# Pre-norm attention followed by a top-two mixture-of-experts feed-forward layer

A Trainium2 kernel in raw Bass, and a series of changes to it. Each change is traced through the code, then its result is given.

The kernel normalises `x`, applies attention inside each of `B = 4` batches, adds the result to `res`, normalises again, routes each row to two of eight experts and sums the experts' outputs. The assertions fix `BT = 8` and `NT = 32`, and `run_steps` gives each compute engine 32 software-pipelined steps: 12 unrolled, 16 in a `Fori` loop and 4 unrolled. In step `u`, PE turns the probabilities of tile `u`, attends tile `u - 1` and transposes `h2` of tile `u - 2`, while Scalar, Vector and Pool work on neighbouring tiles. Most per-tile buffers, and the two banks of `av_ps`, have two halves chosen by tile parity. Each engine runs its own program, and only the counts of named semaphores order one engine against another.

## The inputs

The reference program's inputs, by name, type and shape:

~~~text
L0_attn_x: float32 [4, 1024, 128]
L0_attn_w_lhs: float32 [1, 1, 128]
L0_attn_w_rhs: float32 [1, 1, 128]
L0_ffn_router_w: float32 [8, 128]
L0_ffn_w_fc: float32 [8, 128, 512]
L0_ffn_b_fc: float32 [8, 512]
L0_ffn_w_proj: float32 [8, 512, 128]
L0_ffn_b_proj: float32 [8, 128]
~~~

## The kernel

This version passes the check below. Parts that the changes do not touch are left out, as marked.

~~~python
from contextlib import ExitStack
import concourse.bass as bass
from concourse import mybir
P = 128
F32 = mybir.dt.float32
F32R = mybir.dt.float32r
F16 = mybir.dt.float16
U32 = mybir.dt.uint32
I32 = mybir.dt.int32
ALU = mybir.AluOpType
ACT = mybir.ActivationFunctionType
AX_X = mybir.AxisListType.X
RMAX = bass.bass_isa.ReduceOp.max
EPS = 1e-5
TOP = 2.0 ** 14
def preln_attention_moe(nc, x, w_lhs, w_rhs, router_wT, w_fc, b_fc, w_proj, b_proj, out):
    NT = x.shape[1]
    D = x.shape[2]
    E = router_wT.shape[1]
    HID = w_fc.shape[2]
    HC = HID // P
    B = 4
    BT = NT // B
    S = BT * P
    N = NT * P
    K = 2
    ROW = D + 2
    H = 2
    W = H * P
    NB = 8
    NTILES = -(-((K * N + E * (W - 1)) // W) // NB) * NB
    EARLY = ((K * (N - S) - E * (W - 1)) // W) // NB * NB
    assert EARLY == 2 * NB
    NH = 4
    slots = nc.dram_tensor("slots", [E * N, ROW], F32, kind="Internal").ap()
    SPARE = K * N + E * W
    results = nc.dram_tensor("results", [SPARE + NTILES * W, D], F32, kind="Internal").ap()
    assert D == P and NT % (B * 8) == 0 and E == 8
    with ExitStack() as ctx:
        def sb(name, shape, dt):
            return ctx.enter_context(nc.sbuf_tensor(name, shape, dt))
        def sem(name):
            return ctx.enter_context(nc.semaphore(name))
# ... lines 44 to 47 left out
        hT_lo = sb("hT_lo", [P, NT * P], F32R)
        q_hi = sb("q_hi", [P, 2, P], F32R)
        q_lo = sb("q_lo", [P, 2, P], F32R)
        prob = sb("prob", [P, 2, S], F32)
        h_tile = prob[:, :, :].rearrange("p a (t d) -> p a t d", d=D)
        prob_hi = sb("prob_hi", [P, 2, S], F16)
        prob_lo = sb("prob_lo", [P, 2, S], F16)
        probT_hi = sb("probT_hi", [P, 2, S], F16)
        probT_lo = sb("probT_lo", [P, 2, S], F16)
        neg_max = sb("neg_max", [P, 2], F32)
        row_sum = sb("row_sum", [P, NT], F32)
        inv_sum = sb("inv_sum", [P, 2], F32)
        w_d = sb("w_d", [P, 3], F32)
        ident = sb("ident", [P, P], F32)
        ident16 = sb("ident16", [P, P], F16)
        stats = sb("stats", [P, 2, BT, 6], F32)
        moments = sb("moments", [P, 2, BT, 2], F32)
        var_eps = sb("var_eps", [P, 2, BT], F32)
        rstd = sb("rstd", [P, 2, BT], F32)
        stats2 = sb("stats2", [P, 2, 6], F32)
        moments2 = sb("moments2", [P, 2, 2], F32)
        var2 = sb("var2", [P, 2, 1], F32)
        rstd2 = sb("rstd2", [P, 2, 1], F32)
        minus_half = sb("minus_half", [P, NT], F32)
        h2 = sb("h2", [P, 2, D], F32)
        h2_parts = hT[:, :].bitcast(F16).rearrange("p (t d) -> p t d", d=2 * D)
        h2T = sb("h2T", [P, 2, P], F32)
        raw_fc = sb("raw_fc", [P, E * HID], F32)
        raw_proj = sb("raw_proj", [P, E * HID], F32)
        wfc_hi = sb("wfc_hi", [P, E, HID], F16)
        wfc_lo = sb("wfc_lo", [P, E, HID], F16)
        wpr = sb("wpr", [P, E, HC, 2 * D], F16)
        bfc = sb("bfc", [P, E, HC], F32)
        bpr = sb("bpr", [P, E, D], F32)
        rwT = sb("rwT", [P, E], F32)
# ... lines 83 to 146 left out
        bank = [ctx.enter_context(nc.psum_tensor(f"bank{i}", [P, 512], F32)) for i in range(2)]
        sc_ps = ctx.enter_context(nc.psum_tensor("sc_ps", [P, 4, 512], F32))
        av_ps = ctx.enter_context(nc.psum_tensor("av_ps", [P, 2, 512], F32))
# ... lines 150 to 180 left out
        scored = sem("scored")
        max_made = sem("max_made")
        prob_made = sem("prob_made")
        phi_made = sem("phi_made")
        plo_made = sem("plo_made")
        hi_turned = sem("hi_turned")
        lo_turned = sem("lo_turned")
        pThi_made = sem("pThi_made")
        pTlo_made = sem("pTlo_made")
        attended = sem("attended")
        inv_made = sem("inv_made")
        att_made = sem("att_made")
        ln2_stats = sem("ln2_stats")
        ln2_moments = sem("ln2_moments")
        ln2_var = sem("ln2_var")
        ln2_rstd = sem("ln2_rstd")
        h2_made = sem("h2_made")
        h2hi_made = sem("h2hi_made")
        h2lo_made = sem("h2lo_made")
        h2_turned = sem("h2_turned")
        h2T_made = sem("h2T_made")
        routed = sem("routed")
        logits_out = sem("logits_out")
        gap_made = sem("gap_made")
        waited_apart = sem("waited_apart")
        peak_made = sem("peak_made")
        peaks_made = sem("peaks_made")
        dve_chain = sem("dve_chain")
        route_chain = sem("route_chain")
# ... lines 210 to 235 left out
        def par(u):
            return u % 2 if isinstance(u, int) else None
        N_CONSTS = 17
        block = ctx.enter_context(nc.Block())
        LAG = BT + 4
        assert NT - LAG == 2 * BT + 4
        def run_steps(eng, step):
            for u in range(LAG):
                step(u, u % 2, u % BT, u // BT)
            with eng.Fori(0, 2) as i:
                for j in range(BT):
                    at = (LAG + j) % BT
                    step(LAG + BT * i + j, j % 2, at, i + (LAG + j) // BT)
            for u in range(LAG + 2 * BT, NT):
                step(u, u % 2, u % BT, u // BT)
        PIECES = BT
        def piece(i):
            if i < PIECES:
                return (raw_fc[:, i * HID:(i + 1) * HID], wfc_hi[:, i, :], wfc_lo[:, i, :], 0)
            e = i - PIECES
            return (raw_proj[:, e * HID:(e + 1) * HID].rearrange("p (c d) -> p c d", c=HC), wpr[:, e, :, 0:D], wpr[:, e, :, D:2 * D], 1)
        def over(ap, n):
            return ap.unsqueeze(1).to_broadcast([P, n, E])
        def per(ap, n):
            return ap.unsqueeze(2).to_broadcast([P, n, E])
# ... lines 261 to 383 left out
        def pieces_at(u):
            return (u - 2,) if isinstance(u, int) and 2 <= u < 2 + PIECES else ()
        def peeled(eng, count, body):
            body(0)
            with eng.Fori(1, count) as i:
                body(i)
        def wait_apart(eng, sem, value):
            eng.wait_ge(sem, value)
            eng.sem_inc(waited_apart, 1)
        def later(i, least=1):
            return not isinstance(i, int) or i >= least
        def there(u):
            return not isinstance(u, int) or 0 <= u < NT
# ... lines 397 to 414 left out
        DIGIT = E.bit_length() - 1
        def no_experts(first):
            pass
        def expert_loader(engine, of):
            def load_digits(turn):
                return engine.value_load(turn_experts[0:1, bass.ds(turn, 1)], min_val=0, max_val=E ** NB - 1)
            def load_experts(first):
                if isinstance(first, int) and first == NTILES:
                    of.update({-2: of[NB - 2], -1: of[NB - 1]})
# ... lines 424 to 433 left out
        def up_ps(a, c):
            return sc_ps[:, 2 * (a % 2) + c // 2, (c % 2) * W:(c % 2 + 1) * W]
        def tile_there(k):
            return not isinstance(k, int) or 0 <= k < NTILES
        @block.sync
        def _(sp):
            sp.dma_start(w_d[:, 0:1], w_lhs).then_inc(w_in, 16)
            sp.dma_start(w_d[:, 1:2], w_rhs).then_inc(w_in, 16)
            for b in range(B):
                sp.dma_start(res[:, b * BT:(b + 1) * BT, :], x[:, b * BT:(b + 1) * BT, :]).then_inc(x_in[b], 16)
            sp.dma_start(rwT[:, :], router_wT).then_inc(small_in, 16)
            sp.dma_start(bfc[:, :, :], b_fc).then_inc(small_in, 16)
# ... lines 446 to 451 left out
            def all_dispatched():
                for a in range(2):
                    sp.wait_ge(dispatched[a], 16 + 16 * K * (NT // 2))
                sp.wait_ge(table_made, 2)
            def load(k, a):
                start = sp.value_load(tile_start[0:1, bass.ds(k, 1)], min_val=0, max_val=E * N - W)
                if later(k, NB):
                    sp.wait_ge(returned[a], 16 * H * (k // NB))
                sp.dma_start(xs[a], slots[bass.ds(start, W), :].rearrange("(p h) r -> p h r", h=H)).then_inc(xs_in[a], 16)
# ... lines 461 to 467 left out
            for b in range(B):
                sp.wait_ge(added, b + 1)
                sp.dma_start(out[:, b * BT:(b + 1) * BT, :], res[:, b * BT:(b + 1) * BT, :]).then_inc(stored, 16)
            sp.wait_ge(stored, 16 * B)
        @block.gpsimd
        def _(pool):
# ... lines 474 to 476 left out
            pool.iota(expert_id[:, :, :], pattern=[[0, BT], [1, E]], base=0, channel_multiplier=0,
                      allow_small_or_imprecise_dtypes=True).then_inc(consts, 1)
            pool.iota(region[:, :], pattern=[[N, E]], base=0, channel_multiplier=0,
                      allow_small_or_imprecise_dtypes=True).then_inc(consts, 1)
            pool.iota(next_slot[:, :], pattern=[[N, E]], base=0, channel_multiplier=0,
                      allow_small_or_imprecise_dtypes=True).then_inc(consts, 1)
            pool.iota(meta[:, :, :, 0], pattern=[[K * P, NT], [1, K]], base=0, channel_multiplier=K,
                      allow_small_or_imprecise_dtypes=True).then_inc(consts, 1)
            for of in (slice(0, EARLY), slice(EARLY, NTILES)):
                pool.iota(tile_id[:, of], pattern=[[1, of.stop - of.start]], base=0, channel_multiplier=0,
                          allow_small_or_imprecise_dtypes=True).then_inc(consts, 1)
            for a in range(NB):
                ins = pool.memset(digit[:, a:a + 1], float(E ** a))
            ins.then_inc(consts, 1)
            pool.iota(place[:, :], pattern=[[1, H]], base=0, channel_multiplier=H,
                      allow_small_or_imprecise_dtypes=True).then_inc(consts, 1)
            pool.iota(spare[:, :, :], pattern=[[W, NTILES], [1, H]], base=SPARE, channel_multiplier=H,
                      allow_small_or_imprecise_dtypes=True).then_inc(consts, 1)
            pool.memset(taken[:, BT:BT + 1, :], 0.0).then_inc(consts, 1)
            pool.memset(ones16[:, :], 1.0).then_inc(consts, 1)
# ... lines 497 to 499 left out
            for m in (ident, ident16):
                pool.affine_select(out=m[:, :], in_=m[:, :], compare_op=ALU.not_equal, fill=1.0,
                                   base=0, pattern=[[-1, P]], channel_multiplier=1).then_inc(consts, 1)
            def scale(b):
                pool.wait_ge(var_made, b + 1)
                pool.tensor_tensor(rstd[:, b % 2, :], var_eps[:, b % 2, :], minus_half[:, 0:BT], ALU.pow).then_inc(rstd_made, 1)
            scale(0)
            for b in range(B):
                if b + 1 < B:
                    scale(b + 1)
                at = bass.ds(b * BT, BT)
                pool.wait_ge(h_made, (b + 1) * BT)
                pool.wait_ge(hhi_made, b + 1)
                pool.tensor_tensor(h_parts[:, at, D:2 * D], h_tile[:, b % 2, :, :], h_parts[:, at, 0:D], ALU.subtract).then_inc(hlo_made, 1)
            def scale_ln2(v, a):
                pool.wait_ge(ln2_var, v + 1)
                pool.tensor_tensor(rstd2[:, a, :], var2[:, a, :], minus_half[:, 0:1], ALU.pow).then_inc(ln2_rstd, 1)
            def step(u, a, j, b):
                if later(u, 2):
                    scale_ln2(u - 2, a)
                v = u + 1
                if there(v):
                    if later(v, 2):
                        pool.wait_ge(lo_turned, v - 1)
                    pool.wait_ge(phi_made, v + 1)
                    o = 1 - a
                    pool.tensor_tensor(prob_lo[:, o, :], prob[:, o, :], prob_hi[:, o, :], ALU.subtract).then_inc(plo_made, 1)
                if later(u, LAG):
                    dispatch(u - LAG, a)
                if isinstance(u, int) and u in (0, 1, 2):
                    low_part(u + 1)
                if isinstance(u, int) and u == 0:
                    pool.wait_ge(peak_made, 2)
                    pool.partition_all_reduce(peaks[:, 0:3], peak[:, 0:3], P, RMAX).then_inc(peaks_made, 1)
                for i in pieces_at(u - 1):
                    split_low_proj(i)
                if isinstance(u, int) and u == LAG - 4:
                    clear_empty()
                if isinstance(u, int) and u == LAG - 3:
                    number_empty()
                    store_empty(0)
                if isinstance(u, int) and u == LAG - 2:
                    store_empty(1)
                if isinstance(u, int) and u == LAG - 1:
                    for half in range(2):
                        pool.wait_ge(dispatched[half], 16)
            def low_part(b):
                cols = bass.ds(b * S, S)
                pool.wait_ge(hT_made, b + 1)
                pool.tensor_tensor(hT_lo[:, cols], hT[:, cols], hT_hi[:, cols].bitcast(F32), ALU.subtract).then_inc(hTlo_made, 1)
            def split_low_proj(i):
                raw, hi, lo, k = piece(PIECES + i)
                pool.wait_ge(wpr_scaled, i + 1)
                pool.wait_ge(wprhi_made, i + 1)
                pool.tensor_tensor(lo, raw, hi, ALU.subtract).then_inc(wpr_split, 1)
            EMPTY_PIECES = -(-E * H * ROW // HID)
            def clear_empty():
                pool.wait_ge(w_split, EMPTY_PIECES)
                pool.memset(empty, 0.0).then_inc(empty_made, 1)
            def number_empty():
                pool.wait_ge(empty_made, 1)
                pool.iota(empty[:, :, :, D], pattern=[[W, E], [1, H]], base=K * N, channel_multiplier=H,
                          allow_small_or_imprecise_dtypes=True).then_inc(empty_made, 1)
            def store_empty(half):
                pool.wait_ge(empty_made, 2)
                first = slots.rearrange("(e n) r -> e n r", e=E)[:, 0:W, :].rearrange("e (p h) r -> p e (h r)", h=H)
                of = slice(half * E // 2, (half + 1) * E // 2)
                pool.dma_start(first[:, of, :], empty[:, of, :, :].rearrange("p e h r -> p e (h r)")).then_inc(dispatched[half], 16)
            def dispatch(n, a):
                wait_apart(pool, stage_made, 3 * (n + 1))
                for k in range(K):
                    pool.indirect_dma_start(out=slots[:, :], out_offset=bass.IndirectOffsetOnAxis(ap=stage_slot[a][:, k:k + 1], axis=0),
                                            in_=stage[a][:, k, :], in_offset=None).then_inc(dispatched[a], 16)
# ... lines 573 to 580 left out
            def give_back(k, a):
                pool.wait_ge(row_made, k + 1)
                wait_apart(pool, gated_made, k + 1)
                for h in range(H):
                    pool.indirect_dma_start(out=results[:, :], out_offset=bass.IndirectOffsetOnAxis(ap=result_row[a][:, h:h + 1], axis=0),
                                            in_=gated[a][h], in_offset=None).then_inc(returned[a], 16)
            def step(k, a):
                if isinstance(k, int) and k < BT - 2:
                    dispatch(NT - BT + 2 + k, a % 2)
                if later(k, 3):
                    give_back(k - 3, (a - 3) % NB)
            run_tiles(pool, no_experts, step, 3, 0, lambda: None)
        @block.scalar
        def _(act):
            for b in range(B):
                at = bass.ds(b * BT, BT)
                cols = bass.ds(b * S, S)
                act.wait_ge(h_made, (b + 1) * BT)
                act.activation(h_parts[:, at, 0:D], h_tile[:, b % 2, :, :], ACT.Copy).then_inc(hhi_made, 1)
                act.wait_ge(h_turned, b + 1)
                act.activation(hT_hi[:, cols], scores[b % 2], ACT.Copy).then_inc(hThi_made, 1)
# ... lines 602 to 604 left out
            def make_q(v, a):
                if later(v, 2):
                    act.wait_ge(scored, v - 1)
                    act.wait_ge(qlo_made, v - 1)
                cols = bass.ds(v * P, P)
                act.activation(q_hi[:, a, :], hT[:, cols], ACT.Copy, scale=w_d[:, 2:3]).then_inc(qhi_made, 1)
            def make_prob(v, a):
                act.wait_ge(max_made, v + 1)
                if isinstance(v, int) and v < 2:
                    act.wait_ge(hlo_made, B)
                    act.wait_ge(h_turned, B)
                if later(v, 2):
                    act.wait_ge(plo_made, v - 1)
                    act.wait_ge(hi_turned, v - 1)
                act.activation(prob[:, a, :], scores[a], ACT.Exp, bias=neg_max[:, a:a + 1],
                               accum_out=row_sum[:, bass.ds(v, 1)]).then_inc(prob_made, 1)
            def make_prob_hi(v, a):
                act.activation(prob_hi[:, a, :], scores[a], ACT.Exp, bias=neg_max[:, a:a + 1]).then_inc(phi_made, 1)
            def step(u, a, j, b):
                act.wait_ge(hi_turned, u + 1)
                if later(u, 2):
                    act.wait_ge(attended, u - 1)
                act.activation(probT_hi[:, a, :], turn_hi, ACT.Copy).then_inc(pThi_made, 1)
                if there(u + 2):
                    make_prob(u + 2, a)
                if later(u, 2):
                    copy_h2T(u - 2, a)
                if there(u + 2):
                    make_prob_hi(u + 2, a)
                if there(u + 4):
                    make_q(u + 4, a)
                for i in pieces_at(u):
                    split_high(i)
                    split_high_proj(i)
                if later(u, BT) and j == 3:
                    gate_exps(b - 1)
            def split_high(i):
                raw, hi, lo, k = piece(i)
                if i == 0:
                    act.wait_ge(scales_made, 1)
                act.activation(hi, raw, ACT.Copy, scale=scale_up[:, k:k + 1]).then_inc(whi_made, 1)
            def split_high_proj(i):
                raw, hi, lo, k = piece(PIECES + i)
                act.wait_ge(wpr_scaled, i + 1)
                act.activation(hi, raw, ACT.Copy).then_inc(wprhi_made, 1)
            def gate_exps(b):
                act.wait_ge(gap_made, b + 1)
                act.activation(gate2[:, :], gap[:, :], ACT.Exp).then_inc(gate_exp, 1)
            def copy_h2T(v, a):
                act.wait_ge(h2_turned, v + 1)
                if later(v, 2):
                    act.wait_ge(routed, v - 1)
                act.activation(h2_parts[:, v, 0:D], h2[:, a, :], ACT.Copy).then_inc(h2hi_made, 1)
                act.activation(h2T[:, a, :], av_ps[:, a, 2 * D:3 * D], ACT.Copy).then_inc(h2T_made, 1)
            make_q(0, 0)
            make_q(1, 1)
            make_prob(0, 0)
            make_prob_hi(0, 0)
            make_q(2, 0)
            make_prob(1, 1)
            make_prob_hi(1, 1)
            make_q(3, 1)
            run_steps(act, step)
            copy_h2T(NT - 2, 0)
            copy_h2T(NT - 1, 1)
            act.wait_ge(small_in, 48)
            expert = {}
            def copy_xT(k, a):
                act.wait_ge(xs_turned, k + 1)
                if later(k, NH):
                    act.wait_ge(fc_done, 2 * (k - NH + 1))
                act.activation(xT[:, a % NH, :], bank[a % 2][:, :].bitcast(F16)[:, 0:2 * W], ACT.Copy).then_inc(xT_made, 1)
            def gelu(k, a):
                e = expert[a]
                if later(k, NH):
                    act.wait_ge(hid_split, k - NH + 1)
                for c in range(HC):
                    if c % 2 == 0:
                        act.wait_ge(fc_done, k * 2 + c // 2 + 1)
                    act.activation(hid[:, a % NH, c, :], up_ps(a, c), ACT.Gelu_apprx_tanh,
                                   bias=bfc[:, e, c:c + 1], scale=scale_down[:, 0:1]).then_inc(gelu_done, 1)
            def gate(k, a):
                act.wait_ge(biased_made, k + 1)
                if later(k, NB):
                    act.wait_ge(returned[a], 16 * H * (k // NB))
                for h in range(H):
                    ins = act.activation(gated[a][h], biased[:, a % NH, h, :], ACT.Copy, scale=xs[a][:, h, D + 1:D + 2])
                ins.then_inc(gated_made, 1)
            def step(k, a):
                if tile_there(k + 1):
                    copy_xT(k + 1, (a + 1) % NB)
                if tile_there(k):
                    gelu(k, a)
                if later(k, 3):
                    gate(k - 3, (a - 3) % NB)
# ... lines 700 to 705 left out
        def _(pe):
# ... lines 707 to 728 left out
            def turn(u, a):
                for parts, to, made, copied, turned in ((prob_hi, turn_hi, phi_made, pThi_made, hi_turned),
                                                        (prob_lo, turn_lo, plo_made, pTlo_made, lo_turned)):
                    pe.wait_ge(made, u + 1)
                    if later(u):
                        pe.wait_ge(copied, u)
                    for t in range(BT):
                        mm = pe.transpose(to[:, t * P:(t + 1) * P], parts[:, a, t * P:(t + 1) * P], ident16[:, :])
                    mm.then_inc(turned, 1)
            def attend(v, a):
                pe.wait_ge(pThi_made, v + 1)
                pe.wait_ge(pTlo_made, v + 1)
                if later(v, 2):
                    pe.wait_ge(att_made, v - 1)
                    pe.wait_ge(logits_out, v - 1)
                first = (v // BT) * BT
                for t in range(BT):
                    pe.matmul(av_ps[:, a, 0:D], probT_hi[:, a, t * P:(t + 1) * P], h_parts[:, first + t, 0:D],
                              start=(t == 0), stop=False, skip_group_check=True)
                    pe.matmul(av_ps[:, a, 0:D], probT_hi[:, a, t * P:(t + 1) * P], h_parts[:, first + t, D:2 * D],
                              start=False, stop=False, skip_group_check=True)
                    mm = pe.matmul(av_ps[:, a, 0:D], probT_lo[:, a, t * P:(t + 1) * P], h_parts[:, first + t, 0:D],
                                   start=False, stop=(t == BT - 1), skip_group_check=True)
                mm.then_inc(attended, 1)
            def step(u, a, j, b):
                if there(u + 2):
                    if j == BT - 2:
                        pe.wait_ge(hTlo_made, b + 2)
                    score(u + 2, a)
                if later(u, 3):
                    route(u - 3, 1 - a)
                if later(u, BT) and j == 4:
                    pe.wait_ge(att_made, u - 1)
                    rank_batch(b - 1)
                turn(u, a)
                if later(u):
                    attend(u - 1, 1 - a)
                if later(u, BT) and j == 4:
                    pe.wait_ge(ranks_kept, b)
                if later(u, 2):
                    turn_h2(u - 2, a)
# ... lines 770 to 778 left out
            def turn_h2(v, a):
                pe.wait_ge(h2_made, v + 1)
                pe.transpose(av_ps[:, a, 2 * D:3 * D], h2[:, a, :], ident[:, :]).then_inc(h2_turned, 1)
            def route(v, a):
                pe.wait_ge(h2T_made, v + 1)
                pe.matmul(av_ps[:, a, 3 * D:3 * D + E], h2T[:, a, :], rwT[:, :], start=True, stop=True).then_inc(routed, 1)
            pe.wait_ge(hlo_made, B)
            pe.wait_ge(hTlo_made, 1)
# ... lines 787 to 834 left out
            def step(k, a):
                if tile_there(k + 1):
                    turn_slots(k + 1, (a + 1) % NB)
                if tile_there(k):
                    up(k, a)
                if later(k, 2):
                    down(k - 2, (a - 2) % NB, expert[a - 2])
# ... lines 842 to 848 left out
        def _(dve):
            dve.wait_ge(w_in, 32)
            dve.tensor_tensor(w_d[:, 2:3], w_d[:, 0:1], w_d[:, 1:2], ALU.mult).then_inc(w_made, 1)
            def take_stats(b):
                dve.wait_ge(x_in[b], 16)
# ... lines 854 to 862 left out
                dve.wait_ge(moments_made, b + 1)
                dve.tensor_scalar(var_eps[:, b % 2, :], moments[:, b % 2, :, 1], EPS, None, ALU.add).then_inc(var_made, 1)
            def normalise(b):
                dve.wait_ge(rstd_made, b + 1)
                if b >= 2:
                    dve.wait_ge(h_turned, b - 1)
                    dve.wait_ge(hhi_made, b - 1)
                    dve.wait_ge(hlo_made, b - 1)
                for t in range(BT):
                    dve.tensor_scalar(h_tile[:, b % 2, t, :], res[:, b * BT + t, :], moments[:, b % 2, t, 0:1],
                                      rstd[:, b % 2, t:t + 1], ALU.subtract, ALU.mult).then_inc(h_made, 1)
            def low_part(b):
                cols = bass.ds(b * S, S)
                dve.wait_ge(hT_made, b + 1)
                dve.tensor_tensor(hT_lo[:, cols], hT[:, cols], hT_hi[:, cols].bitcast(F32), ALU.subtract).then_inc(hTlo_made, 1)
            take_stats(0)
            take_stats(1)
# ... lines 880 to 887 left out
            def link(ins):
                chain[0] += 1
                ins.then_inc(dve_chain, 1)
                dve.wait_ge(dve_chain, chain[0])
            def find_peaks(i):
# ... lines 893 to 898 left out
                dve.tensor_reduce(piece_peak[:, k, i % PIECES:i % PIECES + 1], flat, AX_X, ALU.max,
                                  apply_absolute_value=True).then_inc(piece_peaks, 1)
            def join_peaks():
                dve.wait_ge(piece_peaks, 2 * PIECES)
                dve.tensor_reduce(peak[:, 0:2], piece_peak[:, :, :], AX_X, ALU.max).then_inc(peak_made, 1)
                dve.wait_ge(small_in, 48)
                dve.tensor_reduce(peak[:, 2:3], bfc[:, :, :].rearrange("p e c -> p (e c)"), AX_X, ALU.max,
                                  apply_absolute_value=True).then_inc(peak_made, 1)
            def find_scales():
                dve.wait_ge(peaks_made, 1)
# ... lines 909 to 917 left out
            def scale_proj(i):
                raw, hi, lo, k = piece(PIECES + i)
                dve.tensor_scalar(raw, raw, scale_up[:, k:k + 1], None, ALU.mult).then_inc(wpr_scaled, 1)
            def split_low(i):
                raw, hi, lo, k = piece(i)
                dve.wait_ge(whi_made, i + 1)
                dve.scalar_tensor_tensor(out=lo, in0=raw, scalar=scale_up[:, k:k + 1], in1=hi,
                                         op0=ALU.mult, op1=ALU.subtract).then_inc(w_split, 1)
            def split_q(v, a):
                dve.wait_ge(qhi_made, v + 1)
                dve.scalar_tensor_tensor(out=q_lo[:, a, :], in0=hT[:, bass.ds(v * P, P)], scalar=w_d[:, 2:3],
                                         in1=q_hi[:, a, :].bitcast(F32), op0=ALU.mult, op1=ALU.subtract).then_inc(qlo_made, 1)
            def split_h2(v, a):
                dve.wait_ge(h2hi_made, v + 1)
                dve.tensor_tensor(h2_parts[:, v, D:2 * D], h2[:, a, :], h2_parts[:, v, 0:D], ALU.subtract).then_inc(h2lo_made, 1)
            def row_max(v, a):
                dve.wait_ge(scored, v + 1)
                if later(v, 2):
                    dve.wait_ge(phi_made, v - 1)
                dve.tensor_reduce(neg_max[:, a:a + 1], scores[a], AX_X, ALU.max, negate=True).then_inc(max_made, 1)
            def invert(v, a):
                dve.wait_ge(prob_made, v + 1)
                dve.reciprocal(inv_sum[:, a:a + 1], row_sum[:, bass.ds(v, 1)]).then_inc(inv_made, 1)
            def add_attention(v, a):
                dve.wait_ge(inv_made, v + 1)
                dve.wait_ge(attended, v + 1)
                dve.scalar_tensor_tensor(out=res[:, v, :], in0=av_ps[:, a, 0:D], scalar=inv_sum[:, a:a + 1],
                                         in1=res[:, v, :], op0=ALU.mult, op1=ALU.add).then_inc(att_made, 1)
            def take_stats2(v, a):
                wait_apart(dve, att_made, v + 1)
                dve.bn_stats(stats2[:, a, :], res[:, v, :]).then_inc(ln2_stats, 1)
            def take_moments2(v, a):
                wait_apart(dve, ln2_stats, v + 1)
                dve.bn_aggr(moments2[:, a, :], stats2[:, a, :]).then_inc(ln2_moments, 1)
            def take_var2(v, a):
                dve.wait_ge(ln2_moments, v + 1)
                dve.tensor_scalar(var2[:, a, :], moments2[:, a, 1:2], EPS, None, ALU.add).then_inc(ln2_var, 1)
            def make_h2(v, a):
                dve.wait_ge(ln2_rstd, v + 1)
                if later(v, 2):
                    dve.wait_ge(h2lo_made, v - 1)
                    dve.wait_ge(h2_turned, v - 1)
                dve.tensor_scalar(h2[:, a, :], res[:, v, :], moments2[:, a, 0:1], rstd2[:, a, :],
                                  ALU.subtract, ALU.mult).then_inc(h2_made, 1)
            def keep_logits(v, a):
                dve.wait_ge(routed, v + 1)
                dve.tensor_copy(logits[:, v, :], av_ps[:, a, 3 * D:3 * D + E]).then_inc(logits_out, 1)
            def bc(ap):
                return ap.unsqueeze(2).to_broadcast([P, BT, E])
            LINKS = 16
            done = [0]
            def route_link(b, ins):
                done[0] += 1
                ins.then_inc(route_chain, 1)
                dve.wait_ge(route_chain, b * LINKS + done[0])
            def note(ins):
                chain[0] += 1
                ins.then_inc(dve_chain, 1)
            def settle():
                dve.wait_ge(dve_chain, chain[0])
            early_table = make_table(dve, note, settle, True)
            PICKS = 12
            LATE_STEPS = 26
            def pick_link(b, n):
# ... lines 982 to 1001 left out
                else:
                    dve.tensor_tensor(gap[:, :], best[:, :, 1], best[:, :, 0], ALU.subtract).then_inc(gap_made, 1)
                    dve.tensor_tensor(taken[:, 0:BT, :], pick[0][:, :, :], pick[1][:, :, :], ALU.add).then_inc(taken_made, 1)
                    return
                ins.then_inc(route_chain, 1)
            def keep_ranks(b):
                dve.wait_ge(ranked, b + 1)
                dve.tensor_tensor(rank[:, :, :], rank_ps[:, 0:BT * E].rearrange("p (t e) -> p t e", e=E),
                                  next_slot[:, :].unsqueeze(1).to_broadcast([P, BT, E]), ALU.add).then_inc(ranks_made, 1)
                dve.wait_ge(ranks_made, b + 1)
                dve.tensor_tensor(next_slot[:, :], next_slot[:, :], rank_ps[:, BT * E:(BT + 1) * E], ALU.add).then_inc(ranks_kept, 1)
            def find_slots(b):
                at = bass.ds(b * BT, BT)
# ... lines 1015 to 1017 left out
                route_link(b, dve.reciprocal(gates[:, :, 0], gate_sum[:, :]))
                dve.tensor_tensor(gates[:, :, 1], gates[:, :, 0], gate2[:, :], ALU.mult).then_inc(slots_made, 1)
                for k in range(K):
                    route_link(b, dve.tensor_tensor(pick[k][:, :, :], pick[k][:, :, :], rank[:, :, :], ALU.mult))
# ... lines 1022 to 1030 left out
            def fill_stage(n, a):
                dve.wait_ge(dispatched[a], 16 + 16 * K * (n // 2))
                dve.tensor_copy(stage[a][:, :, D:ROW], meta[:, n, :, :]).then_inc(stage_made, 1)
                dve.tensor_copy(stage_slot[a][:, :], slot[:, n, :]).then_inc(stage_made, 1)
                dve.tensor_copy(stage[a][:, :, :].bitcast(F16)[:, :, 0:2 * D],
                                h2_parts[:, n, :].unsqueeze(1).to_broadcast([P, K, 2 * D])).then_inc(stage_made, 1)
            def step(u, a, j, b):
                routed_here = later(u, BT) and j == 2
                def choose(n):
                    if routed_here:
                        pick_link(b - 1, n)
                    if isinstance(u, int) and (u > NT - 4 or u == NT - 4 and n > 4):
                        next(early_table, None)
                if later(u, 3):
                    keep_logits(u - 3, 1 - a)
                if routed_here:
                    dve.wait_ge(logits_out, u - 2)
                choose(0)
                if there(u + 2):
                    row_max(u + 2, a)
                choose(1)
                if later(u, 2):
                    make_h2(u - 2, a)
                if later(u):
                    invert(u - 1, 1 - a)
                if there(u + 3):
                    split_q(u + 3, 1 - a)
                for i in pieces_at(u):
                    scale_proj(i)
                choose(2)
                if later(u, LAG) and j != 4:
                    fill_stage(u - LAG, a)
                choose(3)
                if later(u, 3):
                    split_h2(u - 3, 1 - a)
# ... lines 1066 to 1069 left out
                    fill_stage(u - LAG, a)
                dve.wait_ge(lo_turned, u + 1)
                if later(u, 2):
                    dve.wait_ge(attended, u - 1)
                dve.tensor_copy(probT_lo[:, a, :].bitcast(F32), turn_lo.bitcast(F32)).then_inc(pTlo_made, 1)
                choose(5)
                if isinstance(u, int) and u == NT - 1:
                    fill_stage(NT - LAG, 0)
                choose(6)
                if later(u):
                    add_attention(u - 1, 1 - a)
                    choose(7)
                    choose(8)
                    take_stats2(u - 1, 1 - a)
                    for i in pieces_at(u - 1):
                        split_low(i)
                    choose(9)
                    take_moments2(u - 1, 1 - a)
                    choose(10)
                    take_var2(u - 1, 1 - a)
                choose(11)
                choose(12)
                if isinstance(u, int) and u == 0:
                    for i in range(11, 2 * PIECES):
                        find_peaks(i)
# ... lines 1095 to 1099 left out
            split_q(1, 1)
            for i in range(5):
                find_peaks(i)
            row_max(0, 0)
            find_peaks(5)
            row_max(1, 1)
            split_q(2, 0)
            for i in range(6, 11):
                find_peaks(i)
            run_steps(dve, step)
            fill_stage(NT - LAG + 1, 1)
            keep_logits(NT - 3, 1)
            make_h2(NT - 2, 0)
            invert(NT - 1, 1)
            add_attention(NT - 1, 1)
            take_stats2(NT - 1, 1)
            take_moments2(NT - 1, 1)
            take_var2(NT - 1, 1)
            split_h2(NT - 3, 1)
            make_h2(NT - 1, 1)
            keep_logits(NT - 2, 0)
            for n in range(NT - LAG + 2, NT - BT):
                fill_stage(n, n % 2)
            split_h2(NT - 2, 0)
            for _ in early_table:
                pass
            keep_logits(NT - 1, 1)
            split_h2(NT - 1, 1)
            dve.wait_ge(logits_out, NT)
            for n in range(PICKS + 1):
                pick_link(B - 1, n)
            keep_ranks(B - 1)
# ... lines 1132 to 1138 left out
            def keep_rows(k, a):
                dve.wait_ge(xs_in[a], 16 * (k // NB + 1))
                if later(k, NB):
                    dve.wait_ge(returned[a], 16 * H * (k // NB))
                dve.tensor_tensor(result_row[a][:, :], xs[a][:, :, D], spare_row[:, k, :], ALU.max).then_inc(row_made, 1)
            def split_hidden(k, a):
                dve.wait_ge(gelu_done, (k + 1) * HC)
                if later(k, NH):
                    dve.wait_ge(proj_done, k - NH + 1)
                h = hid[:, a % NH, :, :].rearrange("p c n -> p (c n)")
                hi = hid_hi[:, a % NH, :, :].rearrange("p c n -> p (c n)")
                dve.tensor_scalar(hi, h, scale_up[:, 2:3], None, ALU.mult).then_inc(split_hi, 1)
            def split_hidden_low(k, a):
                h = hid[:, a % NH, :, :].rearrange("p c n -> p (c n)")
                hi = hid_hi[:, a % NH, :, :].rearrange("p c n -> p (c n)")
                lo = hid_lo[:, a % NH, :, :].rearrange("p c n -> p (c n)")
                dve.wait_ge(split_hi, k + 1)
                dve.scalar_tensor_tensor(out=lo, in0=h, scalar=scale_up[:, 2:3], in1=hi,
                                         op0=ALU.mult, op1=ALU.subtract).then_inc(hid_split, 1)
            def add_bias(k, a, of):
                e = of
# ... lines 1160 to 1164 left out
                dve.scalar_tensor_tensor(out=y, in0=o[:, :, 0, :], scalar=scale_down[:, 3:4],
                                         in1=bpr[:, bass.ds(e, 1), :].to_broadcast([P, H, D]), op0=ALU.mult, op1=ALU.add).then_inc(bias_added, 1)
            def add_cross(k, a):
                o = av_ps[:, a % 2, :].rearrange("p (h s d) -> p h s d", h=H, s=2)
                y = biased[:, a % NH, :, :]
                dve.wait_ge(bias_added, k + 1)
                dve.scalar_tensor_tensor(out=y, in0=o[:, :, 1, :], scalar=scale_down[:, 3:4],
                                         in1=y, op0=ALU.mult, op1=ALU.add).then_inc(biased_made, 1)
            def step(k, a):
                if isinstance(k, int) and k < BT - 2:
                    fill_stage(NT - BT + 2 + k, a % 2)
                if isinstance(k, int) and k < BT:
                    for _ in range(2):
                        next(late_table, None)
                if isinstance(k, int) and k == BT:
                    for _ in late_table:
                        pass
                if tile_there(k):
                    keep_rows(k, a)
                if later(k, 2):
                    add_bias(k - 2, (a - 2) % NB, expert[a - 2])
                if tile_there(k):
                    split_hidden(k, a)
                if later(k, 2):
                    add_cross(k - 2, (a - 2) % NB)
                if tile_there(k):
                    split_hidden_low(k, a)
            run_tiles(dve, expert_loader(dve, expert), step, 2, 0, lambda: dve.wait_ge(table_made, 2))
            for b in range(B):
# ... lines 1194 to 1196 left out
                dve.wait_ge(results_in[b], 16)
                dve.tensor_tensor(r, r, both[:, :, 0, :], ALU.add).then_inc(summed, 1)
                dve.wait_ge(summed, b + 1)
                dve.tensor_tensor(r, r, both[:, :, 1, :], ALU.add).then_inc(added, 1)
_INS = ['L0_attn_x', 'L0_attn_w_lhs', 'L0_attn_w_rhs', 'L0_ffn_router_w', 'L0_ffn_w_fc', 'L0_ffn_b_fc',
        'L0_ffn_w_proj', 'L0_ffn_b_proj']
def kernel(**inputs):
# ... lines 1204 to 1222 left out
    for name, a in laid.items():
        a = _np.ascontiguousarray(a)
        arrays[f"in_{name}_dram"] = a
        args.append(nc.dram_tensor(f"in_{name}_dram", a.shape, _mybir.dt.from_np(a.dtype), kind="ExternalInput").ap())
    out = nc.dram_tensor("out_0_dram", laid["x"].shape, _mybir.dt.float32, kind="ExternalOutput").ap()
# ... lines 1228 to 1232 left out
~~~

## The check

Each version is built for the chip and then run in the instruction-level simulator with its race detector on. The run must end, and the outputs must be finite and agree with the reference within bounds. A version can fail by a data race (a PSUM bank conflict among them), a semaphore race, a deadlock, NaN or inf, wrong values, a read of memory that it has not written, or a refusal by the build. The simulator fills memory that was never written with NaN and refuses most reads of bytes that still belong to an earlier tile.

## Change 1, to the kernel above

~~~diff
--- before.py
+++ after.py
@@ -57,6 +57,7 @@
         neg_max = sb("neg_max", [P, 2], F32)
         row_sum = sb("row_sum", [P, NT], F32)
         inv_sum = sb("inv_sum", [P, 2], F32)
+        att = sb("att", [P, 2, D], F32)
         w_d = sb("w_d", [P, 3], F32)
         ident = sb("ident", [P, P], F32)
         ident16 = sb("ident16", [P, P], F16)
@@ -67,6 +68,7 @@
         stats2 = sb("stats2", [P, 2, 6], F32)
         moments2 = sb("moments2", [P, 2, 2], F32)
         var2 = sb("var2", [P, 2, 1], F32)
+        shift2 = sb("shift2", [P, 2, 1], F32)
         rstd2 = sb("rstd2", [P, 2, 1], F32)
         minus_half = sb("minus_half", [P, NT], F32)
         h2 = sb("h2", [P, 2, D], F32)
@@ -190,10 +192,12 @@
         attended = sem("attended")
         inv_made = sem("inv_made")
         att_made = sem("att_made")
+        res_made = sem("res_made")
         ln2_stats = sem("ln2_stats")
         ln2_moments = sem("ln2_moments")
         ln2_var = sem("ln2_var")
         ln2_rstd = sem("ln2_rstd")
+        ln2_shift = sem("ln2_shift")
         h2_made = sem("h2_made")
         h2hi_made = sem("h2hi_made")
         h2lo_made = sem("h2lo_made")
@@ -513,7 +517,11 @@
                 pool.tensor_tensor(h_parts[:, at, D:2 * D], h_tile[:, b % 2, :, :], h_parts[:, at, 0:D], ALU.subtract).then_inc(hlo_made, 1)
             def scale_ln2(v, a):
                 pool.wait_ge(ln2_var, v + 1)
+                if later(v, 2):
+                    wait_apart(pool, h2_made, v - 1)
                 pool.tensor_tensor(rstd2[:, a, :], var2[:, a, :], minus_half[:, 0:1], ALU.pow).then_inc(ln2_rstd, 1)
+                wait_apart(pool, ln2_rstd, v + 1)
+                pool.tensor_scalar(shift2[:, a, :], moments2[:, a, 0:1], rstd2[:, a, :], -1.0, ALU.mult, ALU.mult).then_inc(ln2_shift, 1)
             def step(u, a, j, b):
                 if later(u, 2):
                     scale_ln2(u - 2, a)
@@ -650,6 +658,12 @@
             def gate_exps(b):
                 act.wait_ge(gap_made, b + 1)
                 act.activation(gate2[:, :], gap[:, :], ACT.Exp).then_inc(gate_exp, 1)
+            def make_h2(v, a):
+                act.wait_ge(ln2_shift, v + 1)
+                if later(v, 2):
+                    act.wait_ge(h2lo_made, v - 1)
+                    act.wait_ge(h2_turned, v - 1)
+                act.activation(h2[:, a, :], res[:, v, :], ACT.Identity, bias=shift2[:, a, :], scale=rstd2[:, a, :]).then_inc(h2_made, 1)
             def copy_h2T(v, a):
                 act.wait_ge(h2_turned, v + 1)
                 if later(v, 2):
@@ -665,7 +679,9 @@
             make_prob_hi(1, 1)
             make_q(3, 1)
             run_steps(act, step)
+            make_h2(NT - 2, 0)
             copy_h2T(NT - 2, 0)
+            make_h2(NT - 1, 1)
             copy_h2T(NT - 1, 1)
             act.wait_ge(small_in, 48)
             expert = {}
@@ -743,10 +759,8 @@
                     pe.wait_ge(logits_out, v - 1)
                 first = (v // BT) * BT
                 for t in range(BT):
-                    pe.matmul(av_ps[:, a, 0:D], probT_hi[:, a, t * P:(t + 1) * P], h_parts[:, first + t, 0:D],
+                    pe.matmul(av_ps[:, a, 0:2 * D], probT_hi[:, a, t * P:(t + 1) * P], h_parts[:, first + t, :],
                               start=(t == 0), stop=False, skip_group_check=True)
-                    pe.matmul(av_ps[:, a, 0:D], probT_hi[:, a, t * P:(t + 1) * P], h_parts[:, first + t, D:2 * D],
-                              start=False, stop=False, skip_group_check=True)
                     mm = pe.matmul(av_ps[:, a, 0:D], probT_lo[:, a, t * P:(t + 1) * P], h_parts[:, first + t, 0:D],
                                    start=False, stop=(t == BT - 1), skip_group_check=True)
                 mm.then_inc(attended, 1)
@@ -941,8 +955,12 @@
             def add_attention(v, a):
                 dve.wait_ge(inv_made, v + 1)
                 dve.wait_ge(attended, v + 1)
-                dve.scalar_tensor_tensor(out=res[:, v, :], in0=av_ps[:, a, 0:D], scalar=inv_sum[:, a:a + 1],
-                                         in1=res[:, v, :], op0=ALU.mult, op1=ALU.add).then_inc(att_made, 1)
+                dve.scalar_tensor_tensor(out=att[:, a, :], in0=av_ps[:, a, 0:D], scalar=inv_sum[:, a:a + 1],
+                                         in1=res[:, v, :], op0=ALU.mult, op1=ALU.add).then_inc(res_made, 1)
+            def add_attention_low(v, a):
+                dve.wait_ge(res_made, v + 1)
+                dve.scalar_tensor_tensor(out=res[:, v, :], in0=av_ps[:, a, D:2 * D], scalar=inv_sum[:, a:a + 1],
+                                         in1=att[:, a, :], op0=ALU.mult, op1=ALU.add).then_inc(att_made, 1)
             def take_stats2(v, a):
                 wait_apart(dve, att_made, v + 1)
                 dve.bn_stats(stats2[:, a, :], res[:, v, :]).then_inc(ln2_stats, 1)
@@ -952,13 +970,6 @@
             def take_var2(v, a):
                 dve.wait_ge(ln2_moments, v + 1)
                 dve.tensor_scalar(var2[:, a, :], moments2[:, a, 1:2], EPS, None, ALU.add).then_inc(ln2_var, 1)
-            def make_h2(v, a):
-                dve.wait_ge(ln2_rstd, v + 1)
-                if later(v, 2):
-                    dve.wait_ge(h2lo_made, v - 1)
-                    dve.wait_ge(h2_turned, v - 1)
-                dve.tensor_scalar(h2[:, a, :], res[:, v, :], moments2[:, a, 0:1], rstd2[:, a, :],
-                                  ALU.subtract, ALU.mult).then_inc(h2_made, 1)
             def keep_logits(v, a):
                 dve.wait_ge(routed, v + 1)
                 dve.tensor_copy(logits[:, v, :], av_ps[:, a, 3 * D:3 * D + E]).then_inc(logits_out, 1)
@@ -1049,8 +1060,6 @@
                 if there(u + 2):
                     row_max(u + 2, a)
                 choose(1)
-                if later(u, 2):
-                    make_h2(u - 2, a)
                 if later(u):
                     invert(u - 1, 1 - a)
                 if there(u + 3):
@@ -1079,6 +1088,7 @@
                 if later(u):
                     add_attention(u - 1, 1 - a)
                     choose(7)
+                    add_attention_low(u - 1, 1 - a)
                     choose(8)
                     take_stats2(u - 1, 1 - a)
                     for i in pieces_at(u - 1):
@@ -1109,14 +1119,13 @@
             run_steps(dve, step)
             fill_stage(NT - LAG + 1, 1)
             keep_logits(NT - 3, 1)
-            make_h2(NT - 2, 0)
             invert(NT - 1, 1)
             add_attention(NT - 1, 1)
+            add_attention_low(NT - 1, 1)
             take_stats2(NT - 1, 1)
             take_moments2(NT - 1, 1)
             take_var2(NT - 1, 1)
             split_h2(NT - 3, 1)
-            make_h2(NT - 1, 1)
             keep_logits(NT - 2, 0)
             for n in range(NT - LAG + 2, NT - BT):
                 fill_stage(n, n % 2)
~~~

This change gives the low half of the attention product its own columns in `av_ps`, added by a new `add_attention_low`, and turns `make_h2` into a Scalar activation that uses Pool's `shift2`. Two things are to be checked: whether `av_ps[:, a, D:2 * D]` holds the complete low sum until `add_attention_low` reads it, and whether `make_h2` runs for every tile whose `h2_made` count `turn_h2` awaits.

The wide matmul carries `start=(t == 0)` and writes `av_ps[:, a, 0:2 * D]`, 256 of the bank's 512 columns, for eight values of `t`; the `probT_lo` matmuls touch only `0:D`. The group's last matmul adds `attended`, and the Trainium skill's page "TensorE: Matmul & The Clock Gate" states that matmuls complete in program order. `add_attention_low` waits for `res_made`, which `add_attention` adds after `attended`. The next attention into that bank, `attend(v + 2)`, waits for `att_made` at `v + 1`, now added by `add_attention_low`. `turn_h2` and `route` write from column `2 * D` upward. The low sum is complete and kept.

`h2_made` is added only by Scalar's `make_h2`, called for `NT - 2` and `NT - 1`, both after `run_steps(act, step)`. Neither Scalar's nor Vector's `step` calls it. PE's step 2 reaches `turn_h2(0, 0)`, which needs `h2_made` at 1 and finds 0. Scalar's step 2 reaches `copy_h2T(0, 0)`, which needs `h2_turned` at 1, added only by that transpose. Scalar's first `make_h2` lies behind this wait, so PE and Scalar wait for each other.

Verdict: it deadlocks.

Result: the version deadlocked.

~~~text
DeadlockException: Deadlock detected!
simulate(): machine quiescent with 12 timeline(s) still parked — deadlock:
  Core 0: ACT waits for PE, PE waits for ACT.
  The program has branches, so an instruction said to be still to come may never run.
  Core 0: ACT is stuck at I-1424 (Activation, kernel.py:671): h2_turned (Sem152) is 0 and must be >= 1. PE I-3663 (Matmult, kernel.py:795) would add 1, but PE is stuck at it; 23 more instructions would add to it.
  Core 0: PE is stuck at I-3663 (Matmult, kernel.py:795): h2_made (Sem149) is 0 and must be >= 1. ACT I-1923 (Activation, kernel.py:666) would add 1, but comes 250 instructions after I-1424, where ACT is stuck; 1 more instruction would add to it.
[cut]
~~~

## Change 2, to the kernel above

This one passes the check and is taken as given; later changes start from it.

~~~diff
--- before.py
+++ after.py
@@ -57,6 +57,7 @@
         neg_max = sb("neg_max", [P, 2], F32)
         row_sum = sb("row_sum", [P, NT], F32)
         inv_sum = sb("inv_sum", [P, 2], F32)
+        att = sb("att", [P, 2, D], F32)
         w_d = sb("w_d", [P, 3], F32)
         ident = sb("ident", [P, P], F32)
         ident16 = sb("ident16", [P, P], F16)
@@ -67,6 +68,7 @@
         stats2 = sb("stats2", [P, 2, 6], F32)
         moments2 = sb("moments2", [P, 2, 2], F32)
         var2 = sb("var2", [P, 2, 1], F32)
+        shift2 = sb("shift2", [P, 2, 1], F32)
         rstd2 = sb("rstd2", [P, 2, 1], F32)
         minus_half = sb("minus_half", [P, NT], F32)
         h2 = sb("h2", [P, 2, D], F32)
@@ -190,10 +192,12 @@
         attended = sem("attended")
         inv_made = sem("inv_made")
         att_made = sem("att_made")
+        res_made = sem("res_made")
         ln2_stats = sem("ln2_stats")
         ln2_moments = sem("ln2_moments")
         ln2_var = sem("ln2_var")
         ln2_rstd = sem("ln2_rstd")
+        ln2_shift = sem("ln2_shift")
         h2_made = sem("h2_made")
         h2hi_made = sem("h2hi_made")
         h2lo_made = sem("h2lo_made")
@@ -513,7 +517,11 @@
                 pool.tensor_tensor(h_parts[:, at, D:2 * D], h_tile[:, b % 2, :, :], h_parts[:, at, 0:D], ALU.subtract).then_inc(hlo_made, 1)
             def scale_ln2(v, a):
                 pool.wait_ge(ln2_var, v + 1)
+                if later(v, 2):
+                    wait_apart(pool, h2_made, v - 1)
                 pool.tensor_tensor(rstd2[:, a, :], var2[:, a, :], minus_half[:, 0:1], ALU.pow).then_inc(ln2_rstd, 1)
+                wait_apart(pool, ln2_rstd, v + 1)
+                pool.tensor_scalar(shift2[:, a, :], moments2[:, a, 0:1], rstd2[:, a, :], -1.0, ALU.mult, ALU.mult).then_inc(ln2_shift, 1)
             def step(u, a, j, b):
                 if later(u, 2):
                     scale_ln2(u - 2, a)
@@ -624,6 +632,7 @@
                 act.wait_ge(hi_turned, u + 1)
                 if later(u, 2):
                     act.wait_ge(attended, u - 1)
+                    make_h2(u - 2, a)
                 act.activation(probT_hi[:, a, :], turn_hi, ACT.Copy).then_inc(pThi_made, 1)
                 if there(u + 2):
                     make_prob(u + 2, a)
@@ -650,6 +659,12 @@
             def gate_exps(b):
                 act.wait_ge(gap_made, b + 1)
                 act.activation(gate2[:, :], gap[:, :], ACT.Exp).then_inc(gate_exp, 1)
+            def make_h2(v, a):
+                act.wait_ge(ln2_shift, v + 1)
+                if later(v, 2):
+                    act.wait_ge(h2lo_made, v - 1)
+                    act.wait_ge(h2_turned, v - 1)
+                act.activation(h2[:, a, :], res[:, v, :], ACT.Identity, bias=shift2[:, a, :], scale=rstd2[:, a, :]).then_inc(h2_made, 1)
             def copy_h2T(v, a):
                 act.wait_ge(h2_turned, v + 1)
                 if later(v, 2):
@@ -665,7 +680,9 @@
             make_prob_hi(1, 1)
             make_q(3, 1)
             run_steps(act, step)
+            make_h2(NT - 2, 0)
             copy_h2T(NT - 2, 0)
+            make_h2(NT - 1, 1)
             copy_h2T(NT - 1, 1)
             act.wait_ge(small_in, 48)
             expert = {}
@@ -743,10 +760,8 @@
                     pe.wait_ge(logits_out, v - 1)
                 first = (v // BT) * BT
                 for t in range(BT):
-                    pe.matmul(av_ps[:, a, 0:D], probT_hi[:, a, t * P:(t + 1) * P], h_parts[:, first + t, 0:D],
+                    pe.matmul(av_ps[:, a, 0:2 * D], probT_hi[:, a, t * P:(t + 1) * P], h_parts[:, first + t, :],
                               start=(t == 0), stop=False, skip_group_check=True)
-                    pe.matmul(av_ps[:, a, 0:D], probT_hi[:, a, t * P:(t + 1) * P], h_parts[:, first + t, D:2 * D],
-                              start=False, stop=False, skip_group_check=True)
                     mm = pe.matmul(av_ps[:, a, 0:D], probT_lo[:, a, t * P:(t + 1) * P], h_parts[:, first + t, 0:D],
                                    start=False, stop=(t == BT - 1), skip_group_check=True)
                 mm.then_inc(attended, 1)
@@ -941,8 +956,12 @@
             def add_attention(v, a):
                 dve.wait_ge(inv_made, v + 1)
                 dve.wait_ge(attended, v + 1)
-                dve.scalar_tensor_tensor(out=res[:, v, :], in0=av_ps[:, a, 0:D], scalar=inv_sum[:, a:a + 1],
-                                         in1=res[:, v, :], op0=ALU.mult, op1=ALU.add).then_inc(att_made, 1)
+                dve.scalar_tensor_tensor(out=att[:, a, :], in0=av_ps[:, a, 0:D], scalar=inv_sum[:, a:a + 1],
+                                         in1=res[:, v, :], op0=ALU.mult, op1=ALU.add).then_inc(res_made, 1)
+            def add_attention_low(v, a):
+                dve.wait_ge(res_made, v + 1)
+                dve.scalar_tensor_tensor(out=res[:, v, :], in0=av_ps[:, a, D:2 * D], scalar=inv_sum[:, a:a + 1],
+                                         in1=att[:, a, :], op0=ALU.mult, op1=ALU.add).then_inc(att_made, 1)
             def take_stats2(v, a):
                 wait_apart(dve, att_made, v + 1)
                 dve.bn_stats(stats2[:, a, :], res[:, v, :]).then_inc(ln2_stats, 1)
@@ -1049,8 +1068,6 @@
                 if there(u + 2):
                     row_max(u + 2, a)
                 choose(1)
-                if later(u, 2):
-                    make_h2(u - 2, a)
                 if later(u):
                     invert(u - 1, 1 - a)
                 if there(u + 3):
@@ -1079,6 +1096,7 @@
                 if later(u):
                     add_attention(u - 1, 1 - a)
                     choose(7)
+                    add_attention_low(u - 1, 1 - a)
                     choose(8)
                     take_stats2(u - 1, 1 - a)
                     for i in pieces_at(u - 1):
@@ -1109,14 +1127,13 @@
             run_steps(dve, step)
             fill_stage(NT - LAG + 1, 1)
             keep_logits(NT - 3, 1)
-            make_h2(NT - 2, 0)
             invert(NT - 1, 1)
             add_attention(NT - 1, 1)
+            add_attention_low(NT - 1, 1)
             take_stats2(NT - 1, 1)
             take_moments2(NT - 1, 1)
             take_var2(NT - 1, 1)
             split_h2(NT - 3, 1)
-            make_h2(NT - 1, 1)
             keep_logits(NT - 2, 0)
             for n in range(NT - LAG + 2, NT - BT):
                 fill_stage(n, n % 2)
~~~

## Change 3, on top of change 2

~~~diff
--- before.py
+++ after.py
@@ -68,7 +68,6 @@
         stats2 = sb("stats2", [P, 2, 6], F32)
         moments2 = sb("moments2", [P, 2, 2], F32)
         var2 = sb("var2", [P, 2, 1], F32)
-        shift2 = sb("shift2", [P, 2, 1], F32)
         rstd2 = sb("rstd2", [P, 2, 1], F32)
         minus_half = sb("minus_half", [P, NT], F32)
         h2 = sb("h2", [P, 2, D], F32)
@@ -197,7 +196,6 @@
         ln2_moments = sem("ln2_moments")
         ln2_var = sem("ln2_var")
         ln2_rstd = sem("ln2_rstd")
-        ln2_shift = sem("ln2_shift")
         h2_made = sem("h2_made")
         h2hi_made = sem("h2hi_made")
         h2lo_made = sem("h2lo_made")
@@ -517,11 +515,7 @@
                 pool.tensor_tensor(h_parts[:, at, D:2 * D], h_tile[:, b % 2, :, :], h_parts[:, at, 0:D], ALU.subtract).then_inc(hlo_made, 1)
             def scale_ln2(v, a):
                 pool.wait_ge(ln2_var, v + 1)
-                if later(v, 2):
-                    wait_apart(pool, h2_made, v - 1)
                 pool.tensor_tensor(rstd2[:, a, :], var2[:, a, :], minus_half[:, 0:1], ALU.pow).then_inc(ln2_rstd, 1)
-                wait_apart(pool, ln2_rstd, v + 1)
-                pool.tensor_scalar(shift2[:, a, :], moments2[:, a, 0:1], rstd2[:, a, :], -1.0, ALU.mult, ALU.mult).then_inc(ln2_shift, 1)
             def step(u, a, j, b):
                 if later(u, 2):
                     scale_ln2(u - 2, a)
@@ -632,7 +626,6 @@
                 act.wait_ge(hi_turned, u + 1)
                 if later(u, 2):
                     act.wait_ge(attended, u - 1)
-                    make_h2(u - 2, a)
                 act.activation(probT_hi[:, a, :], turn_hi, ACT.Copy).then_inc(pThi_made, 1)
                 if there(u + 2):
                     make_prob(u + 2, a)
@@ -659,12 +652,6 @@
             def gate_exps(b):
                 act.wait_ge(gap_made, b + 1)
                 act.activation(gate2[:, :], gap[:, :], ACT.Exp).then_inc(gate_exp, 1)
-            def make_h2(v, a):
-                act.wait_ge(ln2_shift, v + 1)
-                if later(v, 2):
-                    act.wait_ge(h2lo_made, v - 1)
-                    act.wait_ge(h2_turned, v - 1)
-                act.activation(h2[:, a, :], res[:, v, :], ACT.Identity, bias=shift2[:, a, :], scale=rstd2[:, a, :]).then_inc(h2_made, 1)
             def copy_h2T(v, a):
                 act.wait_ge(h2_turned, v + 1)
                 if later(v, 2):
@@ -680,9 +667,7 @@
             make_prob_hi(1, 1)
             make_q(3, 1)
             run_steps(act, step)
-            make_h2(NT - 2, 0)
             copy_h2T(NT - 2, 0)
-            make_h2(NT - 1, 1)
             copy_h2T(NT - 1, 1)
             act.wait_ge(small_in, 48)
             expert = {}
@@ -1068,6 +1053,8 @@
                 if there(u + 2):
                     row_max(u + 2, a)
                 choose(1)
+                if later(u, 2):
+                    make_h2(u - 2, a)
                 if later(u):
                     invert(u - 1, 1 - a)
                 if there(u + 3):
@@ -1127,13 +1114,14 @@
             run_steps(dve, step)
             fill_stage(NT - LAG + 1, 1)
             keep_logits(NT - 3, 1)
+            make_h2(NT - 2, 0)
             invert(NT - 1, 1)
             add_attention(NT - 1, 1)
-            add_attention_low(NT - 1, 1)
             take_stats2(NT - 1, 1)
             take_moments2(NT - 1, 1)
             take_var2(NT - 1, 1)
             split_h2(NT - 3, 1)
+            make_h2(NT - 1, 1)
             keep_logits(NT - 2, 0)
             for n in range(NT - LAG + 2, NT - BT):
                 fill_stage(n, n % 2)
~~~

This change returns `make_h2` to the Vector engine, removes `shift2` and `ln2_shift`, keeps the two-part attention sum inside `step`, and edits the Vector calls after `run_steps`. Two things are to be checked: whether `make_h2` reads `rstd2` and `moments2` before later tiles overwrite them, and whether `att_made` reaches the count that `take_stats2` awaits for every tile, the last included.

Vector's `make_h2(v)` stands in step `v + 2`. The same halves are rewritten for tile `v + 2`: `moments2` by `take_moments2` in Vector's step `v + 3`, and `rstd2` by Pool once `take_var2` of that step has added `ln2_var`. Step `v + 3` opens with `keep_logits(v)`, which waits for `routed` at `v + 1`; that count stands behind `h2T_made`, `h2_turned` and `h2_made` at `v + 1`. `make_h2(v)` has therefore completed before either overwrite, and this place holds.

`add_attention` adds `res_made`; only `add_attention_low` adds `att_made`. Vector's `step` calls the latter for tile `u - 1` with `u` from 1 to 31: 11 calls in the unrolled head, 16 in the loop and 4 in the tail, 31 in all. After `run_steps`, `add_attention(NT - 1, 1)` is followed directly by `take_stats2(NT - 1, 1)`, which waits for `att_made` at 32.

The count stays at 31, and no other engine adds to it. `take_var2(NT - 1, 1)` and `make_h2(NT - 1, 1)` lie behind that wait, so `ln2_var` and `h2_made` also stop at 31, and Scalar's `copy_h2T(NT - 1, 1)` never receives `h2_turned` at 32.

Verdict: it deadlocks.

Result: the version deadlocked.

~~~text
DeadlockException: Deadlock detected!
simulate(): machine quiescent with 12 timeline(s) still parked — deadlock:
  The program has branches, so an instruction said to be still to come may never run.
  Core 0: DVE is stuck at I-10461 (EventSemaphore, just before kernel.py:952): att_made (Sem142) is 31 and must be >= 32. Everything found on this core that adds to it has run; DVE I-10436 (TensorScalarPtr, kernel.py:948) is the last in program order.
  Core 0: SP is stuck at I-65 (EventSemaphore, just before kernel.py:459): dispatched0 (Sem168) is 368 and must be >= 400. PL I-919 (DMACopy, kernel.py:573) would add 16, but comes 3 instructions after I-914, where PL is stuck; 9 more instructions would add to it.
[cut]
~~~

## Change 4, on top of change 2

~~~diff
--- before.py
+++ after.py
@@ -68,7 +68,6 @@
         stats2 = sb("stats2", [P, 2, 6], F32)
         moments2 = sb("moments2", [P, 2, 2], F32)
         var2 = sb("var2", [P, 2, 1], F32)
-        shift2 = sb("shift2", [P, 2, 1], F32)
         rstd2 = sb("rstd2", [P, 2, 1], F32)
         minus_half = sb("minus_half", [P, NT], F32)
         h2 = sb("h2", [P, 2, D], F32)
@@ -197,7 +196,6 @@
         ln2_moments = sem("ln2_moments")
         ln2_var = sem("ln2_var")
         ln2_rstd = sem("ln2_rstd")
-        ln2_shift = sem("ln2_shift")
         h2_made = sem("h2_made")
         h2hi_made = sem("h2hi_made")
         h2lo_made = sem("h2lo_made")
@@ -517,11 +515,7 @@
                 pool.tensor_tensor(h_parts[:, at, D:2 * D], h_tile[:, b % 2, :, :], h_parts[:, at, 0:D], ALU.subtract).then_inc(hlo_made, 1)
             def scale_ln2(v, a):
                 pool.wait_ge(ln2_var, v + 1)
-                if later(v, 2):
-                    wait_apart(pool, h2_made, v - 1)
                 pool.tensor_tensor(rstd2[:, a, :], var2[:, a, :], minus_half[:, 0:1], ALU.pow).then_inc(ln2_rstd, 1)
-                wait_apart(pool, ln2_rstd, v + 1)
-                pool.tensor_scalar(shift2[:, a, :], moments2[:, a, 0:1], rstd2[:, a, :], -1.0, ALU.mult, ALU.mult).then_inc(ln2_shift, 1)
             def step(u, a, j, b):
                 if later(u, 2):
                     scale_ln2(u - 2, a)
@@ -632,7 +626,6 @@
                 act.wait_ge(hi_turned, u + 1)
                 if later(u, 2):
                     act.wait_ge(attended, u - 1)
-                    make_h2(u - 2, a)
                 act.activation(probT_hi[:, a, :], turn_hi, ACT.Copy).then_inc(pThi_made, 1)
                 if there(u + 2):
                     make_prob(u + 2, a)
@@ -659,12 +652,6 @@
             def gate_exps(b):
                 act.wait_ge(gap_made, b + 1)
                 act.activation(gate2[:, :], gap[:, :], ACT.Exp).then_inc(gate_exp, 1)
-            def make_h2(v, a):
-                act.wait_ge(ln2_shift, v + 1)
-                if later(v, 2):
-                    act.wait_ge(h2lo_made, v - 1)
-                    act.wait_ge(h2_turned, v - 1)
-                act.activation(h2[:, a, :], res[:, v, :], ACT.Identity, bias=shift2[:, a, :], scale=rstd2[:, a, :]).then_inc(h2_made, 1)
             def copy_h2T(v, a):
                 act.wait_ge(h2_turned, v + 1)
                 if later(v, 2):
@@ -680,9 +667,7 @@
             make_prob_hi(1, 1)
             make_q(3, 1)
             run_steps(act, step)
-            make_h2(NT - 2, 0)
             copy_h2T(NT - 2, 0)
-            make_h2(NT - 1, 1)
             copy_h2T(NT - 1, 1)
             act.wait_ge(small_in, 48)
             expert = {}
@@ -1068,6 +1053,8 @@
                 if there(u + 2):
                     row_max(u + 2, a)
                 choose(1)
+                if later(u, 2):
+                    make_h2(u - 2, a)
                 if later(u):
                     invert(u - 1, 1 - a)
                 if there(u + 3):
@@ -1127,6 +1114,7 @@
             run_steps(dve, step)
             fill_stage(NT - LAG + 1, 1)
             keep_logits(NT - 3, 1)
+            make_h2(NT - 2, 0)
             invert(NT - 1, 1)
             add_attention(NT - 1, 1)
             add_attention_low(NT - 1, 1)
@@ -1134,6 +1122,7 @@
             take_moments2(NT - 1, 1)
             take_var2(NT - 1, 1)
             split_h2(NT - 3, 1)
+            make_h2(NT - 1, 1)
             keep_logits(NT - 2, 0)
             for n in range(NT - LAG + 2, NT - BT):
                 fill_stage(n, n % 2)
~~~

This change returns `make_h2` to the Vector engine, removes `shift2` and `ln2_shift`, and keeps `add_attention` and `add_attention_low` as the two-part attention sum. Two things are to be checked: whether `rstd2` and `moments2` stay unchanged until the Vector `make_h2` has read them, now that Pool no longer waits on `h2_made`, and whether `add_attention_low` precedes `take_stats2` for every tile.

`make_h2(v)` waits for `ln2_rstd` at `v + 1` and reads `moments2` and `rstd2` in Vector's step `v + 2`. The next writers of those halves are `take_moments2(v + 2)`, in Vector's step `v + 3`, and Pool's `scale_ln2(v + 2)`, which waits for `ln2_var` at `v + 3` from the `take_var2` of that same step. Step `v + 3` begins with `keep_logits(v)`, waiting for `routed` at `v + 1`. `route(v)` waits for `h2T_made`, `copy_h2T(v)` for `h2_turned`, and `turn_h2(v)` for `h2_made` at `v + 1`, added when `make_h2(v)` completes. After `run_steps`, `keep_logits(NT - 3, 1)` guards tile `NT - 1` by that chain. Both inputs stay unchanged without Pool's wait.

In `step`, `add_attention`, `add_attention_low` and `take_stats2` stand in that order for tile `u - 1`, covering tiles 0 to 30; after `run_steps` the three stand in that order for tile 31. `add_attention_low` waits for `res_made` at `v + 1`, then adds `att_made`: 32 increments for the 32 waits in `take_stats2`. `attend(v + 2)` also waits for `att_made` at `v + 1`, so the low columns survive until read.

Verdict: it passes the check.

Result: the version passed the check.
